# A change to a kernel

A Trainium2 kernel in raw Bass. Each change is traced through the code before it is run; then its result is given, and at the end why.

## The inputs

From the reference program:

~~~python
kernel_name = 'mk_flamingo_gated_d1_seqx_r4_38a899'
~~~

The reference program's inputs, by name, type and shape:

~~~text
x: float32 [8, 256, 256]
ctx_512: float32 [8, 256, 128]
g_xattn: float32 [1]
g_ffn: float32 [1]
L0_xattn_Wq: float32 [256, 256]
L0_xattn_bq: float32 [256]
L0_xattn_Wk: float32 [128, 256]
L0_xattn_bk: float32 [256]
L0_xattn_Wv: float32 [128, 256]
L0_xattn_bv: float32 [256]
L0_xattn_Wo: float32 [256, 256]
L0_xattn_bo: float32 [256]
L0_ffn_w1: float32 [8, 256, 704]
L0_ffn_w3: float32 [8, 256, 704]
L0_ffn_w2: float32 [8, 704, 256]
~~~

## The kernel

This version passes the check below. Parts that the changes do not touch are left out, as marked.

~~~python
from contextlib import ExitStack
import concourse.bass as bass
from concourse import mybir
F32 = mybir.dt.float32
BF16 = mybir.dt.bfloat16
ALU = mybir.AluOpType
ACT = mybir.ActivationFunctionType
AX_X = mybir.AxisListType.X
P = 128
EPS = 1e-5
PRIME = 32
PARTS = 3
Q_BLOCKS = (0, 0, 0, 1, 1, 2)
K_BLOCKS = (0, 1, 2, 0, 1, 0)
def gated_xattn_expert_ffn(nc, x, ctx_512, g_xattn, g_ffn, Wq, bq, Wk, bk, Wv, bv, Wo, bo,
                           w1, w3, w2, out):
    B, LQ, D = x.shape
    LKV, C = ctx_512.shape[1:]
    H = 16
    DK = D // H
    E, _, F = w1.shape
    TOK = LQ // E
    QT, KT, DT = LQ // P, LKV // P, D // P
# ... lines 24 to 26 left out
    HG = H // 4
    SLOT = P // 4
    ROWS = len(Q_BLOCKS) * DK
    MROWS = 2
    ERING = 8
    SCALE = float(DK) ** -0.5
    assert (QT, KT, DT, C, 2 * FR) == (2, 2, 2, P, P) and B % 2 == 0 and E % 2 == 0
    def shift(i, par, d):
        return i + (par + d) // 2, (par + d) % 2
    with ExitStack() as ctx:
        def sb(name, shape, dt=F32):
            return ctx.enter_context(nc.sbuf_tensor(name, shape, dt))
        def sem(name):
            return ctx.enter_context(nc.semaphore(name))
        ident = sb("ident", [P, P])
# ... lines 42 to 45 left out
        wq_sb = sb("wq_sb", [P, DT, 2, P])
        wk_sb = sb("wk_sb", [P, 2, P])
        wv_sb = sb("wv_sb", [P, D])
        wo_sb = sb("wo_sb", [P, DT, D])
        bq_sb = sb("bq_sb", [P, 2])
        bk_sb = sb("bk_sb", [P, 2])
# ... lines 52 to 54 left out
        bias_out = sb("bias_out", [P, D])
        gates = sb("gates", [P, 2])
        tanh_g = sb("tanh_g", [P, 2])
        x_in = sb("x_in", [P, QT, D])
        ctx_in = sb("ctx_in", [P, KT, C])
        bn1 = sb("bn1", [P, QT, 6])
        mv1 = sb("mv1", [P, QT, 2])
        ln1 = sb("ln1", [P, QT])
        rstd1 = sb("rstd1", [P, QT])
        xn = sb("xn", [P, QT, D])
        xT = sb("xT", [P, DT, LQ])
        cT = sb("cT", [P, LKV])
        q_parts = sb("q_parts", [P, PARTS, 2 * LQ], BF16)
        k_parts = sb("k_parts", [P, PARTS, 2 * LKV], BF16)
        q_rest = sb("q_rest", [P, 2 * LQ])
        k_rest = sb("k_rest", [P, 2 * LKV])
        q_st = sb("q_st", [P, 2, H * LQ], BF16)
        k_st = sb("k_st", [P, 2, H * LKV], BF16)
        v_sb = sb("v_sb", [P, 2, KT, H, SLOT])
        negmax = sb("negmax", [P, 2, QT, H // 2])
        mrow = sb("mrow", [H // 2, 2, MROWS, LQ], BF16)
        probs = sb("probs", [P, ERING, KT * LQ])
        u_sb = sb("u_sb", [P, HG, LQ])
        rden = sb("rden", [P, QT, H])
        attn = sb("attn", [P, QT, D])
        aT = sb("aT", [P, DT, LQ])
        x_res = sb("x_res", [P, QT, D])
        x1 = sb("x1", [P, QT, D])
        bn2 = sb("bn2", [P, QT, 6])
# ... lines 84 to 89 stand in the diff
        w13 = sb("w13", [P, 2, DT, 2 * F])
        w2_sb = sb("w2_sb", [P, 2, FT, D])
        x1_e = sb("x1_e", [P, 2, 2, D])
        silu = sb("silu", [P, 2, B * TOK])
        hid = sb("hid", [P, 2, FT, B * TOK])
        fin = sb("fin", [P, 2, 2, D])
        psum = ctx.enter_context(nc.psum_tensor("psum", [P, 8, 512], F32))
        sT_ps = [psum[:, i, :].rearrange("p (t q) -> p t q", t=KT) for i in (0, 1)]
        max_ps = [psum[:, i, :].rearrange("p (h k) -> p h k", h=2) for i in (2, 3)]
        u_ps = [psum[:, i, :] for i in (4, 5)]
        bank_a, bank_b = psum[:, 6, :], psum[:, 7, :]
# ... lines 101 to 105 left out
        perm_done = sem("perm_done")
# ... lines 107 to 109 left out
        bias_done = sem("bias_done")
# ... lines 111 to 113 left out
        ctx_loaded = sem("ctx_loaded")
        res_loaded = sem("res_loaded")
        bn1_done = sem("bn1_done")
# ... lines 117 to 122 stand in the diff
        cT_done = sem("cT_done")
        cT_ready = sem("cT_ready")
        q_done = sem("q_done")
        k_done = sem("k_done")
        v_done = sem("v_done")
        q_high = sem("q_high")
        k_high = sem("k_high")
        q_rest_done = sem("q_rest_done")
        k_rest_done = sem("k_rest_done")
        mid_done = sem("mid_done")
        q_parts_done = sem("q_parts_done")
        k_parts_done = sem("k_parts_done")
        v_ready = sem("v_ready")
        q_laid = [sem(f"q_laid{i}") for i in range(2)]
        k_laid = [sem(f"k_laid{i}") for i in range(2)]
# ... lines 138 to 141 left out
        m_parts = sem("m_parts")
# ... lines 143 to 145 left out
        pv_done = sem("pv_done")
        u_copied = sem("u_copied")
        uT_done = sem("uT_done")
        rden_done = sem("rden_done")
        attn_ready = sem("attn_ready")
        aT_done = sem("aT_done")
        aT_ready = sem("aT_ready")
        wo_done = sem("wo_done")
        res_ready = sem("res_ready")
        x1_ready = sem("x1_ready")
        x1_stored = sem("x1_stored")
        bn2_done = sem("bn2_done")
# ... lines 158 to 163 stand in the diff
        w13_in = [sem(f"w13_in{i}") for i in range(2)]
        w2_in = [sem(f"w2_in{i}") for i in range(2)]
        x1e_in = [sem(f"x1e_in{i}") for i in range(2)]
# ... lines 167 to 177 left out
        LAID = 16 * len(Q_BLOCKS)
        def settle(eng):
            eng.sem_inc(settled, 1)
        block = ctx.enter_context(nc.Block())
        @block.sync
        def _(sp):
            for s in primed:
                sp.sem_inc(s, PRIME)
            def load_rows(b):
                sp.wait_ge(xn_ready, PRIME + b)
                settle(sp)
                sp.dma_start(x_in[:], x[bass.ds(b, 1)].rearrange("a (t p) d -> p (a t) d", p=P))\
                    .then_inc(x_loaded, 16)
                sp.wait_ge(cT_done, PRIME + b)
                settle(sp)
                sp.dma_start(ctx_in[:], ctx_512[bass.ds(b, 1)].rearrange("a (t p) d -> p (a t) d", p=P))\
                    .then_inc(ctx_loaded, 16)
            def lay_out(i, par, st, blocks, parts, ready, laid):
                b = 2 * i + par
                sp.wait_ge(ready, PRIME + b + 1)
                settle(sp)
                sp.wait_ge(sT_done, PRIME + H * b - H)
# ... lines 200 to 202 left out
            def lay_k(i, par):
                lay_out(i, par, k_st, K_BLOCKS, k_parts, k_parts_done, k_laid)
            def lay_q(i, par):
                lay_out(i, par, q_st, Q_BLOCKS, q_parts, q_parts_done, q_laid)
            def lay_max(i, par, half):
                b = 2 * i + par
                sp.wait_ge(m_parts, 2 * b + half + 1)
                for r in range(MROWS):
                    sp.dma_start(q_st[ROWS + r:ROWS + r + 1, par, half * (H // 2) * LQ:(half + 1) * (H // 2) * LQ],
                                 mrow[:, half, r, :]).then_inc(m_laid[half], 16)
            def load_weights(e, par):
                for t, (w, c0) in enumerate(((w1, 0), (w3, FM * P))):
# ... lines 215 to 218 left out
                    sp.dma_start(w13[:, par, :, c1:c1 + FR], src[:, :, FM * P:F]).then_inc(w13_in[par], 16)
            def load_down(e, par):
                src = w2[bass.ds(e, 1)]
# ... lines 222 to 229 left out
            def store_out(e, par):
                sp.wait_ge(fin_done, PRIME + e + 1)
# ... lines 232 to 236 left out
            for dst, src in ((wq_nat[:], Wq.rearrange("(k p) n -> p k n", p=P)),
# ... lines 238 to 245 left out
                             (gates[:, 1:2], g_ffn.partition_broadcast(P))):
                sp.dma_start(dst, src, allow_slow_non_contiguous=True).then_inc(weights_in, 16)
            load_rows(1)
# ... lines 249 to 283 stand in the diff
            with sp.Fori(0, E // 2 - 1) as i:
                for par in range(2):
                    e = 2 * i + par
                    sp.wait_ge(gu_done, FT * (e + 1))
                    settle(sp)
                    load_weights(e + 2, par)
                    sp.wait_ge(down_done, PRIME + e + 1)
# ... lines 291 to 296 left out
            for par in range(2):
                sp.wait_ge(out_stored[par], PRIME + 32 * (E // 2))
        @block.gpsimd
        def _(pool):
            pool.memset(ident[:], 0.0).then_inc(ident_zero, 1)
# ... lines 302 to 304 left out
            pool.affine_select(out=ident[:], in_=ident[:], compare_op=ALU.not_equal, fill=1.0, base=0,
                               pattern=[[-1, P]], channel_multiplier=1).then_inc(consts_ready, 1)
# ... lines 307 to 360 stand in the diff
            act.activation(tanh_g[:], gates[:], ACT.Tanh).then_inc(tanh_done, 1)
            act.wait_ge(consts_ready, N_CONSTS)
            act.preload_act_table_set("natural_log_exp_and_others")
            def inv_std(b, mv, ln, rstd, stats_done, ln_done, rstd_done):
                act.wait_ge(stats_done, b + 1)
                act.activation(ln[:], mv[:, :, 1], ACT.Ln, bias=eps[:, 0:1]).then_inc(ln_done, 1)
                act.wait_ge(ln_done, b + 1)
                act.activation(rstd[:], ln[:], ACT.Exp, scale=-0.5).then_inc(rstd_done, 1)
            def inv_std1(b):
                inv_std(b, mv1, ln1, rstd1, stats1_done, ln1_done, rstd1_done)
            def inv_std2(b):
                inv_std(b, mv2, ln2, rstd2, stats2_done, ln2_done, rstd2_done)
# ... lines 373 to 379 stand in the diff
                act.activation(cT[:], bank_b[:, 0:LKV], ACT.Copy).then_inc(cT_ready, 1)
            def high(b, bank, bias, parts, done, high_done):
                act.wait_ge(done, PRIME + b + 1)
                for g in range(2):
                    last = act.activation(parts[:, 0, g * LQ:(g + 1) * LQ], bank[:, g * LQ:(g + 1) * LQ],
# ... lines 385 to 452 stand in the diff
                    act.wait_ge(hid_done, PRIME + FT * e + m - 1)
                    rows = P if m < FM else FR
                    act.activation(silu[0:rows, m % 2, :], psum[0:rows, m, 0:B * TOK], ACT.Silu)\
                       .then_inc(silu_done, 1)
            gates_of(0)
            with act.Fori(0, E // 2 - 1) as i:
# ... lines 459 to 462 left out
        def _(dve):
            def stats(b, src, bn, mv, bn_done, stats_done):
                for t in range(QT):
                    last = dve.bn_stats(bn[:, t, :], src[:, t, :])
                last.then_inc(bn_done, 1)
                dve.wait_ge(bn_done, b + 1)
                settle(dve)
                for t in range(QT):
                    last = dve.bn_aggr(mv[:, t, :], bn[:, t, :])
                last.then_inc(stats_done, 1)
            def stats1(b):
                dve.wait_ge(x_loaded, 16 * (b + 1))
                dve.wait_ge(xn_ready, PRIME + b)
                stats(b, x_in, bn1, mv1, bn1_done, stats1_done)
            def rest(b, bank, bias, parts, left, high_done, parts_done, rest_done):
                dve.wait_ge(high_done, b + 1)
                dve.wait_ge(parts_done, PRIME + b)
                for g in range(2):
                    cols = slice(g * LQ, (g + 1) * LQ)
                    last = dve.scalar_tensor_tensor(out=left[:, cols], in0=bank[:, cols], scalar=bias[:, g:g + 1],
# ... lines 483 to 491 stand in the diff
                if u % 8 == 0:
                    dve.wait_ge(mT_done, PRIME + 2 * b + half - 1)
                dve.tensor_reduce(negmax[:, half, t, 2 * pair:2 * pair + 2], max_ps[u % 2], AX_X, ALU.max,
                                  negate=True).then_inc(max_done, 1)
            def max_parts(b, half):
                bank = (bank_b, bank_a)[half]
                dve.wait_ge(mT_done, PRIME + 2 * b + half + 1)
                dve.wait_ge(m_laid[half], PRIME + 16 * MROWS * b)
                dve.tensor_copy(mrow[:, half, 0, :], bank[0:H // 2, 0:LQ]).then_inc(m_high, 1)
                dve.wait_ge(m_high, 2 * b + half + 1)
                dve.tensor_tensor(mrow[:, half, 1, :], bank[0:H // 2, 0:LQ], mrow[:, half, 0, :], ALU.subtract)\
                   .then_inc(m_parts, 1)
            dve.memset(v_sb[:].rearrange("p a t h c -> p (a t h c)"), 0.0).then_inc(pads_zero, 1)
# ... lines 505 to 507 left out
            dve.memset(v_sb[:, :, :, :, DK:DK + 1].rearrange("p a t h c -> p (a t h) c"), 1.0).then_inc(pads_zero, 1)
            stats1(0)
            dve.wait_ge(weights_in, 16 * N_WEIGHTS)
            for g in range(2):
                for k in range(DT):
                    dve.tensor_copy(wq_sb[:, k, g, :].rearrange("p (d h) -> p d h", d=DK),
                                    wq_nat[:, k, :].rearrange("p (h g d) -> p g d h", g=2, d=DK)[:, g])
                last = dve.tensor_copy(wk_sb[:, g, :].rearrange("p (d h) -> p d h", d=DK),
                                       wk_nat[:].rearrange("p (h g d) -> p g d h", g=2, d=DK)[:, g])
            last.then_inc(perm_done, 1)
            dve.wait_ge(consts_ready, N_CONSTS)
# ... lines 519 to 582 stand in the diff
                    if m == 0:
                        dve.wait_ge(down_done, PRIME + e - 1)
                    if m < FM:
                        dve.tensor_tensor(hid[:, par, m, :], silu[:, m % 2, :], psum[:, m, B * TOK:2 * B * TOK],
                                          ALU.mult).then_inc(hid_done, 1)
                    else:
                        dve.tensor_tensor(hid[0:FR, par, m, :], silu[0:FR, m % 2, :], psum[FR:P, m, 0:B * TOK],
                                          ALU.mult).then_inc(hid_done, 1)
            def finish(e, i, par):
# ... lines 592 to 594 left out
                dve.scalar_tensor_tensor(out=fin[:, par].rearrange("p n d -> p (n d)"), in0=down_ps[par],
                                         scalar=tanh_g[:, 1:2], in1=x1_e[:, par].rearrange("p n d -> p (n d)"),
                                         op0=ALU.mult, op1=ALU.add).then_inc(fin_done, 1)
# ... lines 598 to 607 left out
        def _(pe):
            pe.wait_ge(consts_ready, N_CONSTS)
            def transpose_ctx(b):
                pe.wait_ge(ctx_loaded, 16 * (b + 1))
# ... lines 612 to 640 stand in the diff
                last.then_inc(v_done, 1)
            def score_max(i, par, u):
                b = 2 * i + par
                half, pair, t = u // 8, u % 8 // 2, u % 2
                if u == 0:
                    pe.wait_ge(q_laid[par], LAID * (i + 1))
                    pe.wait_ge(k_laid[par], LAID * (i + 1))
                pe.wait_ge(max_done, PRIME + 16 * b + u - 1)
                for n in range(2):
                    h = half * (H // 2) + 2 * pair + n
                    last = pe.matmul(max_ps[u % 2][:, n, :], q_st[0:ROWS, par, h * LQ + t * P:h * LQ + (t + 1) * P],
                                     k_st[0:ROWS, par, h * LKV:(h + 1) * LKV], start=True, stop=True)
                last.then_inc(max_scores, 1)
            def transpose_max(b, half):
                pe.wait_ge(max_done, PRIME + 16 * b + 8 * (half + 1))
                for t in range(QT):
# ... lines 657 to 675 stand in the diff
            last.then_inc(bvo_done, 1)
# ... lines 677 to 690 stand in the diff
                        pe.wait_ge(m_laid[h // 8], PRIME + 16 * MROWS * (b + 1))
                    pe.wait_ge(exp_done, PRIME + H * b + h - 1)
                    for t in range(KT):
                        last = pe.matmul(sT_ps[h % 2][:, t, :],
# ... lines 695 to 803 stand in the diff
                tok = x2T[:].rearrange("p k (b q) -> p k b q", b=B)[:, :, :, bass.ds(e * TOK, TOK)]
                for m in range(FT):
                    pe.wait_ge(hid_done, PRIME + FT * e + m + 1 - FT)
                    for n in range(2 if m < FM else 1):
                        c = n * FM * P + m * P if m < FM else 2 * FM * P
                        for k in range(DT):
# ... lines 810 to 851 left out
~~~

## The check

Each version is built for the chip and then run in the instruction-level simulator with its race detector on. The run must end, and the outputs must be finite and agree with the reference within bounds. A version can fail by a data race, a semaphore race, a deadlock, NaN or inf, wrong values, a read of memory that it has not written, or a refusal by the build. The simulator fills memory that was never written with NaN and refuses most reads of bytes that still belong to an earlier tile.

## Change 1, to the kernel above

~~~diff
--- before.py
+++ after.py
@@ -84,6 +84,8 @@
         mv2 = sb("mv2", [P, QT, 2])
         ln2 = sb("ln2", [P, QT])
         rstd2 = sb("rstd2", [P, QT])
+        shift1 = sb("shift1", [P, QT])
+        shift2 = sb("shift2", [P, QT])
         x2n = sb("x2n", [P, QT, D])
         x2T = sb("x2T", [P, DT, B * LQ])
         x1_dram = nc.dram_tensor("x1_dram", (B, LQ, D), F32, kind="Internal").ap()
@@ -117,6 +119,7 @@
         stats1_done = sem("stats1_done")
         ln1_done = sem("ln1_done")
         rstd1_done = sem("rstd1_done")
+        shift1_done = sem("shift1_done")
         xn_ready = sem("xn_ready")
         xT_done = sem("xT_done")
         xT_ready = sem("xT_ready")
@@ -158,6 +161,7 @@
         stats2_done = sem("stats2_done")
         ln2_done = sem("ln2_done")
         rstd2_done = sem("rstd2_done")
+        shift2_done = sem("shift2_done")
         x2n_ready = sem("x2n_ready")
         x2T_done = sem("x2T_done")
         x2T_ready = sem("x2T_ready")
@@ -249,35 +253,39 @@
             lay_k(0, 0)
             lay_q(0, 0)
             lay_k(0, 1)
+            load_rows(2)
+            lay_max(0, 0, 0)
             lay_q(0, 1)
-            lay_max(0, 0, 0)
-            lay_max(0, 0, 1)
             for e in range(2):
                 load_weights(e, e)
                 load_down(e, e)
-            def step(i, par, project, maxima):
-                b = 2 * i + par
-                if project:
-                    load_rows(b + 2)
-                sp.dma_start(x_res[:], x[bass.ds(b, 1)].rearrange("a (t p) d -> p (a t) d", p=P))\
-                    .then_inc(res_loaded, 16)
-                if project:
-                    lay_k(i + 1, par)
-                if maxima:
-                    lay_max(*shift(i, par, 1), 0)
-                if project:
-                    lay_q(i + 1, par)
-                if maxima:
-                    lay_max(*shift(i, par, 1), 1)
+            def store_x1(b):
                 sp.wait_ge(x1_ready, b + 1)
                 settle(sp)
                 sp.dma_start(x1_dram[bass.ds(b, 1)].rearrange("a (t p) d -> p (a t) d", p=P), x1[:])\
                     .then_inc(x1_stored, 16)
-            with sp.Fori(0, B // 2 - 1) as i:
-                step(i, 0, True, True)
+            def step(i, par, project, maxima, tail=True, load=True):
+                b = 2 * i + par
+                lay_max(i, par, 1)
+                if maxima:
+                    lay_max(*shift(i, par, 1), 0)
+                if tail:
+                    store_x1(b - 1)
+                sp.dma_start(x_res[:], x[bass.ds(b, 1)].rearrange("a (t p) d -> p (a t) d", p=P))\
+                    .then_inc(res_loaded, 16)
+                if load:
+                    load_rows(b + 3)
+                if project:
+                    lay_k(i + 1, par)
+                    lay_q(i + 1, par)
+            step(0, 0, True, True, tail=False)
+            with sp.Fori(0, B // 2 - 2) as i:
                 step(i, 1, True, True)
-            step(B // 2 - 1, 0, False, True)
-            step(B // 2 - 1, 1, False, False)
+                step(i + 1, 0, True, True)
+            step(B // 2 - 2, 1, True, True, load=False)
+            step(B // 2 - 1, 0, False, True, load=False)
+            step(B // 2 - 1, 1, False, False, load=False)
+            store_x1(B - 1)
             sp.wait_ge(x1_stored, PRIME + 16 * B)
             for e in range(2):
                 load_x1(e, e)
@@ -307,54 +315,62 @@
             pool.wait_ge(consts_ready, N_CONSTS)
             pool.memset(k_st[ROWS:ROWS + MROWS, :, :].bitcast(mybir.dt.uint32), 0x3F803F80).then_inc(pads_done, 1)
             pool.wait_ge(pads_done, 1)
+            def norm(src, mv, rstd, moved, moved_done, count, dst):
+                pool.scalar_tensor_tensor(out=moved[:], in0=mv[:, :, 0], scalar=-1.0, in1=rstd[:],
+                                          op0=ALU.mult, op1=ALU.mult).then_inc(moved_done, 1)
+                pool.wait_ge(moved_done, count)
+                settle(pool)
+                for t in range(QT):
+                    last = pool.tensor_scalar(dst[:, t, :], src[:, t, :], rstd[:, t:t + 1], moved[:, t:t + 1],
+                                              ALU.mult, ALU.add)
+                return last
             def norm1(b):
                 pool.wait_ge(rstd1_done, b + 1)
                 pool.wait_ge(xT_done, PRIME + b)
                 settle(pool)
-                for t in range(QT):
-                    last = pool.tensor_scalar(xn[:, t, :], x_in[:, t, :], mv1[:, t, 0:1], rstd1[:, t:t + 1],
-                                              ALU.subtract, ALU.mult)
-                last.then_inc(xn_ready, 1)
+                norm(x_in, mv1, rstd1, shift1, shift1_done, b + 1, xn).then_inc(xn_ready, 1)
+            def norm2(b):
+                pool.wait_ge(rstd2_done, b + 1)
+                pool.wait_ge(x2T_done, PRIME + b)
+                settle(pool)
+                norm(x1, mv2, rstd2, shift2, shift2_done, b + 1, x2n).then_inc(x2n_ready, 1)
             def cut(n, b, parts, rest, rest_done, parts_done):
                 pool.wait_ge(rest_done, b + 1)
                 settle(pool)
-                pool.tensor_scalar(parts[:, 1, :], rest[:], 1.0, None, ALU.mult).then_inc(mid_done, 1)
+                pool.tensor_scalar(parts[:, 1, :], rest[:], 1.0, 0.0, ALU.mult, ALU.add).then_inc(mid_done, 1)
                 pool.wait_ge(mid_done, 2 * b + n + 1)
-                pool.tensor_tensor(parts[:, 2, :], rest[:], parts[:, 1, :], ALU.subtract).then_inc(parts_done, 1)
-            def cut_both(b):
-                cut(0, b, q_parts, q_rest, q_rest_done, q_parts_done)
-                cut(1, b, k_parts, k_rest, k_rest_done, k_parts_done)
-            norm1(0)
-            cut_both(0)
-            norm1(1)
-            pool.wait_ge(q_laid[0], LAID)
-            pool.wait_ge(k_laid[0], LAID)
-            cut_both(1)
-            def step(i, par, project):
-                b = 2 * i + par
+                settle(pool)
+                pool.scalar_tensor_tensor(out=parts[:, 2, :], in0=rest[:], scalar=1.0, in1=parts[:, 1, :],
+                                          op0=ALU.mult, op1=ALU.subtract).then_inc(parts_done, 1)
+            def cut_k(b):
+                cut(0, b, k_parts, k_rest, k_rest_done, k_parts_done)
+            def cut_q(b):
+                cut(1, b, q_parts, q_rest, q_rest_done, q_parts_done)
+            for b in range(2):
+                norm1(b)
+                cut_k(b)
+                cut_q(b)
+            def step(b, project, tail=True):
                 if project:
                     norm1(b + 2)
-                pool.wait_ge(res_loaded, 16 * (b + 1))
-                pool.wait_ge(bias_done, 1)
-                pool.tensor_tensor(x_res[:], x_res[:], bias_out[:].unsqueeze(1).to_broadcast([P, QT, D]), ALU.add)\
-                    .then_inc(res_ready, 1)
-                if project:
-                    ip, pp = shift(i, par, 1)
-                    pool.wait_ge(q_laid[pp], LAID * (ip + 1))
-                    pool.wait_ge(k_laid[pp], LAID * (ip + 1))
-                    cut_both(b + 2)
-                pool.wait_ge(rstd2_done, b + 1)
-                pool.wait_ge(x2T_done, PRIME + b)
-                settle(pool)
-                for t in range(QT):
-                    last = pool.tensor_scalar(x2n[:, t, :], x1[:, t, :], mv2[:, t, 0:1], rstd2[:, t:t + 1],
-                                              ALU.subtract, ALU.mult)
-                last.then_inc(x2n_ready, 1)
-            with pool.Fori(0, B // 2 - 1) as i:
-                step(i, 0, True)
-                step(i, 1, True)
-            step(B // 2 - 1, 0, False)
-            step(B // 2 - 1, 1, False)
+                    cut_k(b + 2)
+                if tail:
+                    pool.wait_ge(res_loaded, 16 * b)
+                    pool.wait_ge(bias_done, 1)
+                    pool.tensor_tensor(x_res[:], x_res[:], bias_out[:].unsqueeze(1).to_broadcast([P, QT, D]),
+                                       ALU.add).then_inc(res_ready, 1)
+                if project:
+                    cut_q(b + 2)
+                if tail:
+                    norm2(b - 1)
+            step(0, True, tail=False)
+            with pool.Fori(0, B // 2 - 2) as i:
+                step(2 * i + 1, True)
+                step(2 * i + 2, True)
+            step(B - 3, True)
+            step(B - 2, False)
+            step(B - 1, False)
+            step(B, False)
         @block.scalar
         def _(act):
             act.wait_ge(weights_in, 16 * N_WEIGHTS)
@@ -373,7 +389,7 @@
             def copy_xT(b):
                 act.wait_ge(xT_done, PRIME + b + 1)
                 act.wait_ge(q_done, PRIME + b)
-                act.activation(xT[:].rearrange("p k q -> p (k q)"), bank_a, ACT.Copy).then_inc(xT_ready, 1)
+                act.activation(xT[:].rearrange("p k q -> p (k q)"), bank_b, ACT.Copy).then_inc(xT_ready, 1)
             def copy_cT(b):
                 act.wait_ge(cT_done, PRIME + b + 1)
                 act.wait_ge(v_done, PRIME + b)
@@ -385,68 +401,78 @@
                                           ACT.Identity, bias=bias[:, g:g + 1])
                 last.then_inc(high_done, 1)
             def high_q(b):
-                high(b, bank_b, bq_sb, q_parts, q_done, q_high)
+                high(b, bank_a, bq_sb, q_parts, q_done, q_high)
             def high_k(b):
-                high(b, bank_a, bk_sb, k_parts, k_done, k_high)
+                high(b, bank_b, bk_sb, k_parts, k_done, k_high)
             def copy_v(b, par):
                 act.wait_ge(v_done, PRIME + b + 1)
                 act.activation(v_sb[:, par, :, :, 0:DK],
                                bank_a.rearrange("p (t h d) -> p t h d", t=KT, h=H), ACT.Copy).then_inc(v_ready, 1)
             for b in range(2):
+                copy_cT(b)
+                if b == 1:
+                    act.wait_ge(k_laid[0], LAID)
+                high_k(b)
                 inv_std1(b)
-                copy_cT(b)
                 copy_xT(b)
                 if b == 1:
                     act.wait_ge(q_laid[0], LAID)
-                    act.wait_ge(k_laid[0], LAID)
                 high_q(b)
-                high_k(b)
                 copy_v(b, b)
-            def step(i, par, project):
+            def copy_u(b, n):
+                act.wait_ge(pv_done, PRIME + HG * b + 2 * n + 2)
+                act.wait_ge(uT_done, PRIME + QT * b)
+                act.activation(u_sb[:, 2 * n:2 * n + 2, :].rearrange("p g q -> p (g q)"), u_ps[n],
+                               ACT.Copy).then_inc(u_copied, 1)
+            def copy_aT(b):
+                act.wait_ge(aT_done, PRIME + b + 1)
+                act.wait_ge(wo_done, PRIME + b)
+                act.activation(aT[:].rearrange("p k q -> p (k q)"), bank_b, ACT.Copy).then_inc(aT_ready, 1)
+            def copy_x2T(b):
+                act.wait_ge(x2T_done, PRIME + b + 1)
+                act.activation(x2T[:, :, bass.ds(b * LQ, LQ)], bank_b.rearrange("p (k q) -> p k q", k=DT),
+                               ACT.Copy).then_inc(x2T_ready, 1)
+            def step(i, par, project, tail=True):
                 b = 2 * i + par
                 ip, pp = shift(i, par, 1)
-                def exp(h):
+                for h in range(H):
                     act.wait_ge(sT_done, PRIME + H * b + h + 1)
                     if h % 4 == 0:
                         act.wait_ge(pv_done, PRIME + HG * b + h // 4 - 1)
                     act.activation(probs[:, h % ERING, :], sT_ps[h % 2].rearrange("p t q -> p (t q)"), ACT.Exp,
                                    scale=SCALE).then_inc(exp_done, 1)
-                def copy_u(n):
-                    act.wait_ge(pv_done, PRIME + HG * b + 2 * n + 2)
-                    act.wait_ge(uT_done, PRIME + QT * b)
-                    act.activation(u_sb[:, 2 * n:2 * n + 2, :].rearrange("p g q -> p (g q)"), u_ps[n],
-                                   ACT.Copy).then_inc(u_copied, 1)
-                for h in range(H):
-                    exp(h)
+                    if project and h == 0:
+                        inv_std1(b + 2)
                     if project and h == 1:
-                        inv_std1(b + 2)
-                    if project and h == 2:
                         copy_cT(b + 2)
-                    if project and h == 5:
+                    if project and h == 4:
+                        act.wait_ge(k_laid[pp], LAID * (ip + 1))
+                        high_k(b + 2)
+                    if project and h == 6:
                         copy_xT(b + 2)
-                    if project and h == 8:
+                    if project and h == 9:
                         act.wait_ge(q_laid[pp], LAID * (ip + 1))
                         high_q(b + 2)
-                    if project and h == 9:
-                        act.wait_ge(k_laid[pp], LAID * (ip + 1))
-                        high_k(b + 2)
-                    if h == 10:
-                        copy_u(0)
-                copy_u(1)
+                    if tail and h == 11:
+                        copy_aT(b - 1)
+                    if h == 12:
+                        copy_u(b, 0)
                 if project:
                     copy_v(b + 2, par)
-                act.wait_ge(aT_done, PRIME + b + 1)
-                act.wait_ge(wo_done, PRIME + b)
-                act.activation(aT[:].rearrange("p k q -> p (k q)"), bank_b, ACT.Copy).then_inc(aT_ready, 1)
-                inv_std2(b)
-                act.wait_ge(x2T_done, PRIME + b + 1)
-                act.activation(x2T[:, :, bass.ds(b * LQ, LQ)], bank_b.rearrange("p (k q) -> p k q", k=DT),
-                               ACT.Copy).then_inc(x2T_ready, 1)
-            with act.Fori(0, B // 2 - 1) as i:
-                step(i, 0, True)
+                copy_u(b, 1)
+                if tail:
+                    inv_std2(b - 1)
+                    copy_x2T(b - 1)
+            step(0, 0, True, tail=False)
+            with act.Fori(0, B // 2 - 2) as i:
                 step(i, 1, True)
+                step(i + 1, 0, True)
+            step(B // 2 - 2, 1, True)
             step(B // 2 - 1, 0, False)
             step(B // 2 - 1, 1, False)
+            copy_aT(B - 1)
+            inv_std2(B - 1)
+            copy_x2T(B - 1)
             def gates_of(e):
                 for m in range(FT):
                     act.wait_ge(gu_done, FT * e + m + 1)
@@ -483,9 +509,9 @@
                                                     in1=parts[:, 0, cols], op0=ALU.add, op1=ALU.subtract)
                 last.then_inc(rest_done, 1)
             def rest_q(b):
-                rest(b, bank_b, bq_sb, q_parts, q_rest, q_high, q_parts_done, q_rest_done)
+                rest(b, bank_a, bq_sb, q_parts, q_rest, q_high, q_parts_done, q_rest_done)
             def rest_k(b):
-                rest(b, bank_a, bk_sb, k_parts, k_rest, k_high, k_parts_done, k_rest_done)
+                rest(b, bank_b, bk_sb, k_parts, k_rest, k_high, k_parts_done, k_rest_done)
             def row_max(b, u):
                 half, pair, t = u // 8, u % 8 // 2, u % 2
                 dve.wait_ge(max_scores, 16 * b + u + 1)
@@ -519,64 +545,69 @@
             for k in range(DT):
                 last = dve.tensor_scalar(bv_wide[:, k, :], ones[:], bv_col[:, k:k + 1], None, ALU.mult)
             last.then_inc(bvw_done, 1)
-            rest_q(0)
             rest_k(0)
             stats1(1)
+            rest_q(0)
+            rest_k(1)
             rest_q(1)
-            rest_k(1)
             for u in range(16):
                 row_max(0, u)
-                if u % 8 == 7:
-                    max_parts(0, u // 8)
+                if u == 7:
+                    max_parts(0, 0)
             dve.wait_ge(bvo_done, 1)
             dve.tensor_tensor(bias_out[:], u_ps[0][:, 0:D], bo_row[:], ALU.add).then_inc(bvw_done, 1)
             dve.wait_ge(bvw_done, 2)
             dve.wait_ge(tanh_done, 1)
             dve.tensor_scalar(bias_out[:], bias_out[:], tanh_g[:, 0:1], None, ALU.mult).then_inc(bias_done, 1)
-            def step(i, par, project, maxima):
-                b = 2 * i + par
-                def divide(t):
-                    bank = (bank_b, bank_a)[t].rearrange("p (h c) -> p h c", h=H)
-                    dve.wait_ge(uT_done, PRIME + QT * b + t + 1)
-                    dve.reciprocal(rden[:, t, :], bank[:, :, DK]).then_inc(rden_done, 1)
-                    dve.wait_ge(rden_done, QT * b + t + 1)
-                    if t == 0:
-                        dve.wait_ge(aT_done, PRIME + b)
-                    dve.tensor_tensor(attn[:, t, :].rearrange("p (h d) -> p h d", h=H), bank[:, :, 0:DK],
-                                      rden[:, t, :].unsqueeze(2).to_broadcast([P, H, DK]), ALU.mult)\
-                       .then_inc(attn_ready, 1)
-                def residual():
-                    dve.wait_ge(wo_done, PRIME + b + 1)
-                    dve.wait_ge(res_ready, b + 1)
-                    dve.wait_ge(x1_stored, PRIME + 16 * b)
-                    dve.wait_ge(x2n_ready, PRIME + b)
-                    dve.scalar_tensor_tensor(out=x1[:].rearrange("p t d -> p (t d)"), in0=bank_a,
-                                             scalar=tanh_g[:, 0:1], in1=x_res[:].rearrange("p t d -> p (t d)"),
-                                             op0=ALU.mult, op1=ALU.add).then_inc(x1_ready, 1)
-                    dve.wait_ge(x1_ready, b + 1)
-                    stats(b, x1, bn2, mv2, bn2_done, stats2_done)
+            def divide(b, t):
+                bank = bank_a.rearrange("p (h c) -> p h c", h=H)
+                dve.wait_ge(uT_done, PRIME + QT * b + t + 1)
+                dve.reciprocal(rden[:, t, :], bank[:, :, DK]).then_inc(rden_done, 1)
+                dve.wait_ge(rden_done, QT * b + t + 1)
+                if t == 0:
+                    dve.wait_ge(aT_done, PRIME + b)
+                dve.tensor_tensor(attn[:, t, :].rearrange("p (h d) -> p h d", h=H), bank[:, :, 0:DK],
+                                  rden[:, t, :].unsqueeze(2).to_broadcast([P, H, DK]), ALU.mult)\
+                   .then_inc(attn_ready, 1)
+            def residual(b):
+                dve.wait_ge(wo_done, PRIME + b + 1)
+                dve.wait_ge(res_ready, b + 1)
+                dve.wait_ge(x1_stored, PRIME + 16 * b)
+                dve.wait_ge(x2n_ready, PRIME + b)
+                dve.scalar_tensor_tensor(out=x1[:].rearrange("p t d -> p (t d)"), in0=bank_a,
+                                         scalar=tanh_g[:, 0:1], in1=x_res[:].rearrange("p t d -> p (t d)"),
+                                         op0=ALU.mult, op1=ALU.add).then_inc(x1_ready, 1)
+                dve.wait_ge(x1_ready, b + 1)
+                stats(b, x1, bn2, mv2, bn2_done, stats2_done)
+            def step(b, project, maxima, tail=True):
+                max_parts(b, 1)
                 if project:
                     stats1(b + 2)
-                    rest_q(b + 2)
+                if tail:
+                    divide(b - 1, 0)
+                if project:
                     rest_k(b + 2)
+                if tail:
+                    divide(b - 1, 1)
                 for u in range(16):
                     if maxima:
                         row_max(b + 1, u)
-                        if u == 7:
-                            max_parts(b + 1, 0)
-                    if u == 7:
-                        divide(0)
-                    if u == 8:
-                        divide(1)
-                    if u == 10:
-                        residual()
-                if maxima:
-                    max_parts(b + 1, 1)
-            with dve.Fori(0, B // 2 - 1) as i:
-                step(i, 0, True, True)
-                step(i, 1, True, True)
-            step(B // 2 - 1, 0, False, True)
-            step(B // 2 - 1, 1, False, False)
+                    if project and u == 4:
+                        rest_q(b + 2)
+                    if maxima and u == 7:
+                        max_parts(b + 1, 0)
+                    if tail and u == 8:
+                        residual(b - 1)
+            step(0, True, True, tail=False)
+            with dve.Fori(0, B // 2 - 2) as i:
+                step(2 * i + 1, True, True)
+                step(2 * i + 2, True, True)
+            step(B - 3, True, True)
+            step(B - 2, False, True)
+            step(B - 1, False, False)
+            divide(B - 1, 0)
+            divide(B - 1, 1)
+            residual(B - 1)
             def hidden(e, par):
                 for m in range(FT):
                     dve.wait_ge(silu_done, FT * e + m + 1)
@@ -612,29 +643,27 @@
                 for t in range(KT):
                     last = pe.transpose(bank_b[:, t * P:(t + 1) * P], ctx_in[:, t, :], ident[:])
                 last.then_inc(cT_done, 1)
+            def project_k(b):
+                pe.wait_ge(cT_ready, b + 1)
+                for g in range(2):
+                    last = pe.matmul(bank_b[:, g * LKV:(g + 1) * LKV], wk_sb[:, g, :], cT[:], start=True, stop=True)
+                last.then_inc(k_done, 1)
             def transpose_x(b):
                 pe.wait_ge(xn_ready, PRIME + b + 1)
+                pe.wait_ge(k_rest_done, b + 1)
                 for k in range(DT):
                     for t in range(QT):
-                        last = pe.transpose(bank_a[:, k * LQ + t * P:k * LQ + (t + 1) * P],
+                        last = pe.transpose(bank_b[:, k * LQ + t * P:k * LQ + (t + 1) * P],
                                             xn[:, t, k * P:(k + 1) * P], ident[:])
                 last.then_inc(xT_done, 1)
-            def project_q(b):
+            def project_q(b, g):
                 pe.wait_ge(xT_ready, b + 1)
-                pe.wait_ge(cT_ready, b + 1)
-                for g in range(2):
-                    for k in range(DT):
-                        last = pe.matmul(bank_b[:, g * LQ:(g + 1) * LQ], wq_sb[:, k, g, :], xT[:, k, :],
-                                         start=(k == 0), stop=(k == DT - 1))
-                last.then_inc(q_done, 1)
-            def project_k(b):
-                pe.wait_ge(cT_ready, b + 1)
-                pe.wait_ge(xT_ready, b + 1)
-                for g in range(2):
-                    last = pe.matmul(bank_a[:, g * LKV:(g + 1) * LKV], wk_sb[:, g, :], cT[:], start=True, stop=True)
-                last.then_inc(k_done, 1)
+                for k in range(DT):
+                    last = pe.matmul(bank_a[:, g * LQ:(g + 1) * LQ], wq_sb[:, k, g, :], xT[:, k, :],
+                                     start=(k == 0), stop=(k == DT - 1))
+                if g == 1:
+                    last.then_inc(q_done, 1)
             def project_v(b):
-                pe.wait_ge(k_rest_done, b + 1)
                 for t in range(KT):
                     last = pe.matmul(bank_a[:, t * D:(t + 1) * D], cT[:, t * P:(t + 1) * P], wv_sb[:],
                                      start=True, stop=True)
@@ -657,19 +686,20 @@
                     last = pe.transpose((bank_b, bank_a)[half][0:H // 2, t * P:(t + 1) * P],
                                         negmax[:, half, t, :], ident[:])
                 last.then_inc(mT_done, 1)
-            transpose_ctx(0)
-            transpose_x(0)
-            pe.wait_ge(perm_done, 1)
-            project_q(0)
-            project_k(0)
-            project_v(0)
-            pe.wait_ge(q_rest_done, 1)
-            transpose_ctx(1)
-            pe.wait_ge(v_ready, 1)
-            transpose_x(1)
-            project_q(1)
-            project_k(1)
-            project_v(1)
+            for b in range(2):
+                if b == 1:
+                    pe.wait_ge(xT_ready, 1)
+                transpose_ctx(b)
+                if b == 0:
+                    pe.wait_ge(perm_done, 1)
+                project_k(b)
+                transpose_x(b)
+                if b == 1:
+                    pe.wait_ge(v_ready, 1)
+                project_q(b, 0)
+                project_q(b, 1)
+                pe.wait_ge(q_rest_done, b + 1)
+                project_v(b)
             pe.wait_ge(bvw_done, 1)
             for k in range(DT):
                 last = pe.matmul(u_ps[0][:, 0:D], bv_wide[:, k, :], wo_sb[:, k, :], start=(k == 0), stop=(k == DT - 1))
@@ -677,14 +707,38 @@
             for u in range(16):
                 score_max(0, 0, u)
                 if u == 7:
-                    pe.wait_ge(q_rest_done, 2)
+                    pe.wait_ge(xT_ready, 2)
                     transpose_max(0, 0)
-            pe.wait_ge(v_ready, 2)
-            transpose_max(0, 1)
             pe.wait_ge(pads_done, 1)
             pe.wait_ge(pads_zero, 4)
             pe.wait_ge(bias_done, 1)
-            def step(i, par, project, maxima):
+            def transpose_u(b, t):
+                pe.wait_ge(u_copied, PRIME + 2 * b + 2)
+                for g in range(HG):
+                    last = pe.transpose(bank_a[:, g * P:(g + 1) * P], u_sb[:, g, t * P:(t + 1) * P], ident[:])
+                last.then_inc(uT_done, 1)
+            def transpose_attn(b):
+                pe.wait_ge(attn_ready, QT * b + QT)
+                for k in range(DT):
+                    for t in range(QT):
+                        last = pe.transpose(bank_b[:, k * LQ + t * P:k * LQ + (t + 1) * P],
+                                            attn[:, t, k * P:(k + 1) * P], ident[:])
+                last.then_inc(aT_done, 1)
+            def project_out(b, t):
+                pe.wait_ge(aT_ready, b + 1)
+                for k in range(DT):
+                    last = pe.matmul(bank_a[:, t * D:(t + 1) * D], aT[:, k, t * P:(t + 1) * P],
+                                     wo_sb[:, k, :], start=(k == 0), stop=(k == DT - 1))
+                if t == QT - 1:
+                    last.then_inc(wo_done, 1)
+            def transpose_x2(b):
+                pe.wait_ge(x2n_ready, PRIME + b + 1)
+                for k in range(DT):
+                    for t in range(QT):
+                        last = pe.transpose(bank_b[:, k * LQ + t * P:k * LQ + (t + 1) * P],
+                                            x2n[:, t, k * P:(k + 1) * P], ident[:])
+                last.then_inc(x2T_done, 1)
+            def step(i, par, project, maxima, tail=True, projected=True):
                 b = 2 * i + par
                 def score(h):
                     if h % 8 == 0:
@@ -695,109 +749,135 @@
                                          k_st[0:ROWS + MROWS, par, h * LKV + t * P:h * LKV + (t + 1) * P],
                                          q_st[0:ROWS + MROWS, par, h * LQ:(h + 1) * LQ], start=True, stop=True)
                     last.then_inc(sT_done, 1)
-                def values(g):
+                def values(g, t):
                     if g == 0:
                         pe.wait_ge(v_ready, b + 1)
                     pe.wait_ge(exp_done, PRIME + H * b + 4 * g + 4)
                     if g % 2 == 0:
                         pe.wait_ge(u_copied, PRIME + 2 * b + g // 2 - 1)
-                    for t in range(KT):
-                        for n in range(4):
-                            h = 4 * g + n
-                            last = pe.matmul(u_ps[g // 2][SLOT * n:SLOT * (n + 1), g % 2 * LQ:(g % 2 + 1) * LQ],
-                                             v_sb[:, par, t, h, :], probs[:, h % ERING, t * LQ:(t + 1) * LQ],
-                                             start=(t == 0), stop=(t == KT - 1))
-                    last.then_inc(pv_done, 1)
+                    for n in range(4):
+                        h = 4 * g + n
+                        last = pe.matmul(u_ps[g // 2][SLOT * n:SLOT * (n + 1), g % 2 * LQ:(g % 2 + 1) * LQ],
+                                         v_sb[:, par, t, h, :], probs[:, h % ERING, t * LQ:(t + 1) * LQ],
+                                         start=(t == 0), stop=(t == KT - 1))
+                    if t == KT - 1:
+                        last.then_inc(pv_done, 1)
                 def maxi(u):
                     if maxima:
                         score_max(*shift(i, par, 1), u)
-                def transpose_u(t):
-                    pe.wait_ge(u_copied, PRIME + 2 * b + 2)
-                    for g in range(HG):
-                        last = pe.transpose((bank_b, bank_a)[t][:, g * P:(g + 1) * P],
-                                            u_sb[:, g, t * P:(t + 1) * P], ident[:])
-                    last.then_inc(uT_done, 1)
+                if projected:
+                    pe.wait_ge(v_ready, b + 2)
+                else:
+                    pe.wait_ge(x1_ready, b - 1)
+                transpose_max(b, 1)
                 score(0)
                 score(1)
                 if project:
-                    pe.wait_ge(x2T_ready, PRIME + b)
                     pe.wait_ge(m_parts, 2 * b + 1)
+                    pe.wait_ge(x2T_ready, PRIME + b - 1)
                     transpose_ctx(b + 2)
-                for h in range(2, 6):
-                    score(h)
-                values(0)
-                if project:
+                score(2)
+                if tail:
                     pe.wait_ge(m_parts, 2 * b + 2)
+                    transpose_u(b - 1, 0)
+                score(3)
+                if project:
+                    project_k(b + 2)
+                score(4)
+                score(5)
+                values(0, 0)
+                if tail:
+                    pe.wait_ge(attn_ready, QT * b - 1)
+                    transpose_u(b - 1, 1)
+                score(6)
+                values(0, 1)
+                if project:
                     transpose_x(b + 2)
-                for h in range(6, 9):
-                    score(h)
-                if project:
-                    project_q(b + 2)
+                score(7)
+                maxi(0)
+                score(8)
+                maxi(1)
+                if project:
+                    if tail:
+                        pe.wait_ge(attn_ready, QT * b)
+                    else:
+                        pe.wait_ge(m_parts, 2 * b + 2)
+                    project_q(b + 2, 0)
+                maxi(2)
                 score(9)
-                values(1)
-                if project:
-                    project_k(b + 2)
-                maxi(0)
-                for h in range(10, 13):
-                    score(h)
-                    maxi(h - 9)
-                score(13)
-                values(2)
+                values(1, 0)
+                maxi(3)
+                score(10)
+                values(1, 1)
                 maxi(4)
-                for h in range(14, 16):
-                    score(h)
-                    maxi(h - 9)
-                values(3)
+                if project:
+                    project_q(b + 2, 1)
+                maxi(5)
+                score(11)
+                maxi(6)
+                if tail:
+                    if project:
+                        pe.wait_ge(xT_ready, b + 3)
+                    else:
+                        pe.wait_ge(x2T_ready, PRIME + b - 1)
+                    transpose_attn(b - 1)
+                score(12)
                 maxi(7)
-                if maxima:
+                if tail:
                     if project:
                         pe.wait_ge(q_rest_done, b + 3)
+                    project_out(b - 1, 0)
+                score(13)
+                if maxima:
+                    if tail:
+                        pe.wait_ge(aT_ready, b)
                     else:
-                        pe.wait_ge(x2T_ready, PRIME + b)
+                        pe.wait_ge(xT_ready, b + 3)
                     transpose_max(b + 1, 0)
-                if project:
+                if tail:
+                    project_out(b - 1, 1)
+                maxi(8)
+                values(2, 0)
+                score(14)
+                maxi(9)
+                values(2, 1)
+                score(15)
+                maxi(10)
+                if project:
+                    if tail:
+                        pe.wait_ge(x1_ready, b)
+                    else:
+                        pe.wait_ge(q_rest_done, b + 3)
                     project_v(b + 2)
-                if maxima:
-                    pe.wait_ge(m_parts, 2 * b + 3)
-                else:
-                    pe.wait_ge(x2T_ready, PRIME + b)
-                transpose_u(0)
-                maxi(8)
-                if project:
-                    pe.wait_ge(v_ready, b + 3)
-                elif maxima:
-                    pe.wait_ge(m_parts, 2 * b + 2)
-                transpose_u(1)
-                maxi(9)
-                pe.wait_ge(attn_ready, QT * b + QT)
-                for k in range(DT):
-                    for t in range(QT):
-                        last = pe.transpose(bank_b[:, k * LQ + t * P:k * LQ + (t + 1) * P],
-                                            attn[:, t, k * P:(k + 1) * P], ident[:])
-                last.then_inc(aT_done, 1)
-                maxi(10)
-                pe.wait_ge(aT_ready, b + 1)
-                for t in range(QT):
-                    for k in range(DT):
-                        last = pe.matmul(bank_a[:, t * D:(t + 1) * D], aT[:, k, t * P:(t + 1) * P],
-                                         wo_sb[:, k, :], start=(k == 0), stop=(k == DT - 1))
-                last.then_inc(wo_done, 1)
-                for u in range(11, 16):
-                    maxi(u)
-                pe.wait_ge(x2n_ready, PRIME + b + 1)
-                for k in range(DT):
-                    for t in range(QT):
-                        last = pe.transpose(bank_b[:, k * LQ + t * P:k * LQ + (t + 1) * P],
-                                            x2n[:, t, k * P:(k + 1) * P], ident[:])
-                last.then_inc(x2T_done, 1)
-                if maxima:
-                    pe.wait_ge(x1_ready, b + 1)
-                    transpose_max(b + 1, 1)
-            with pe.Fori(0, B // 2 - 1) as i:
-                step(i, 0, True, True)
+                maxi(11)
+                values(3, 0)
+                maxi(12)
+                values(3, 1)
+                maxi(13)
+                maxi(14)
+                if tail:
+                    if maxima:
+                        pe.wait_ge(m_parts, 2 * b + 3)
+                    else:
+                        pe.wait_ge(aT_ready, b)
+                    transpose_x2(b - 1)
+                maxi(15)
+            step(0, 0, True, True, tail=False)
+            with pe.Fori(0, B // 2 - 2) as i:
                 step(i, 1, True, True)
+                step(i + 1, 0, True, True)
+            step(B // 2 - 2, 1, True, True)
             step(B // 2 - 1, 0, False, True)
-            step(B // 2 - 1, 1, False, False)
+            step(B // 2 - 1, 1, False, False, projected=False)
+            pe.wait_ge(x1_ready, B - 1)
+            transpose_u(B - 1, 0)
+            pe.wait_ge(attn_ready, QT * B - 1)
+            transpose_u(B - 1, 1)
+            pe.wait_ge(x2T_ready, PRIME + B - 1)
+            transpose_attn(B - 1)
+            for t in range(QT):
+                project_out(B - 1, t)
+            transpose_x2(B - 1)
             pe.wait_ge(x2T_ready, PRIME + B)
             def gate_up(e, i, par):
                 pe.wait_ge(w13_in[par], 64 * (i + 1))
~~~

### Trace

1. The diff in order.
   - Tensors and semaphores: `shift1`, `shift2` ([P,2] fp32), `shift1_done`, `shift2_done`.
   - Sync: `step` is rotated so that the tail of batch b-1 (`store_x1`) runs in step b. `load_rows` runs three batches ahead, and `lay_max(i, par, 1)` moves to the head of the step.
   - Pool: `norm` computes `in * rstd + moved`. `cut` uses `scalar_tensor_tensor`, with k now n=0 and q n=1. The residual add and `norm2` handle b-1.
   - Scalar: `copy_xT` and `high_k` read `bank_b`, and `high_q` reads `bank_a`. Copies move between exps, and `copy_v(b + 2, par)` now precedes `copy_u(b, 1)`.
   - Vector: `rest_k` reads bank_b and `rest_q` reads bank_a. `divide` uses bank_a for both t, and `max_parts(b, 1)` opens the step.
   - PE: projections, values and output projection are split and interleaved. The bank waits are rewritten.

2. `norm`: who writes `moved` before it is read? `scalar_tensor_tensor(out=moved[:]...)` increments `moved_done`, and `pool.wait_ge(moved_done, count)` precedes the `tensor_scalar` reads. Count is b+1, with one increment per batch for each of shift1 and shift2. Rewriting `shift1` for b+1 follows `xT_done >= PRIME + b + 1`, whose transposes followed `xn_ready`, so the older reads are over. All operands are in SBUF, which suits Pool, an engine without PSUM access.

3. `cut`: `mid_done` is waited at `2*b+n+1`. For b=0, k raises it to 1 and q to 2; for b=1, 3 and 4. The Pool order k, q matches n=0, 1. The direct wait on `k_laid`/`q_laid` is gone from Pool. Could `parts[:,1]` be overwritten while batch b-1 is being laid out? Scalar's `act.wait_ge(k_laid[pp], LAID * (ip + 1))` precedes `high_k`, then `k_high` → `rest_k` → `k_rest_done` → `cut_k`. The chain carries the wait, and the same holds for q.

4. Prologue on bank_b: `transpose_ctx(0)`, then `project_k(0)` after `cT_ready >= 1`, then `transpose_x(0)` after `k_rest_done >= 1`. `rest_k` itself waited on `k_high`, so both readers are finished. `transpose_ctx(1)` waits on `xT_ready >= 1`. Bank_a: `project_q(0)`, then `project_v(0)` after `q_rest_done >= 1`, then `project_q(1)` after `v_ready >= 1`. `transpose_max(0,0)` waits on `xT_ready >= 2`. Every reuse is ordered.

5. Could the prologue stall? Sync issues `lay_k(0,0)`, `lay_q(0,0)`, `lay_k(0,1)`, `load_rows(2)`, `lay_max(0,0,0)`, `lay_q(0,1)`. `lay_max` needs `m_parts >= 1`, hence row_max 0 to 7, which need only q_laid[0] and k_laid[0] plus the earlier projections. `load_rows(2)` needs xn_ready and cT_done of 34, both reached by batch 1. Nothing there needs `q_laid[1]`, so it proceeds.

6. PE `step(0)`, with no tail: `v_ready >= 2`, then `transpose_max(0,1)` on bank_a; scores 0 and 1; `m_parts >= 1`, then `transpose_ctx(2)`; `project_k(2)`; scores 4 and 5; values(0,0); and so on. Vector runs `max_parts(0,1)`, `stats1(2)`, `rest_k(2)`, then row_max. `rest_q(2)` after u=4 needs `high_q(2)`, which follows exp(9). PE issues score(9) and `project_q(2,1)` before maxi(7), the first request needing row_max 5. No cycle appears. `score(8)` needs m_laid[1], fed by `lay_max(0,0,1)` after `m_parts >= 2`.

7. `probs` ring: exp(8) waits for `pv_done >= PRIME + 1`, met by values(0,1). Exp(12) waits for PRIME+2, met by values(1,1), which precedes score(12) on PE. Slots 0 to 3 and 4 to 7 are each free before reuse.

8. `copy_v(b + 2, par)` writes `v_sb[:, par, :, :, 0:DK]`, the same par half that batch b's `values` read as `v_sb[:, par, t, h, :]`. Does anything hold it until `values(3, ·)` has finished? Before the change the order was `copy_u(1)`, whose wait is `pv_done >= PRIME + HG*b + 4`, and then `copy_v`. That wait covered all four groups. Now the order is:
   `if project: copy_v(b + 2, par)` and then `copy_u(b, 1)`.
   `copy_v` waits only on `v_done >= PRIME + b + 3` for batch b+2.

9. Where does PE raise that `v_done`? In step b the order is `score(15)`, `maxi(10)`, `project_v(b + 2)`, `maxi(11)`, `values(3, 0)`, `maxi(12)`, `values(3, 1)`. `project_v` therefore precedes both parts of values(3). The Trainium skill says PE matmuls start and complete in program order, so `v_done` proves values 0 to 2 finished but says nothing about values(3).

10. Do Scalar's other waits help? For b=0 they are exp(12): `pv_done >= 34`; `copy_u(0,0)`: `pv_done >= 34`; exp(15): `sT_done >= 48`. None reaches 36, the count after values(3,1). In the other direction, `values(3,0)` waits on `exp_done >= 48`, raised by exp(15) before `copy_v`, so it is not ordered against `copy_v` either. For b=0, after exp(15) and `v_done >= 35`, Scalar overwrites heads 12 to 15 of `v_sb[:, 0]` with batch 2's V while PE reads them for batch 0. The engines run independently, so this is an unordered write against a read. It repeats in every step with `project` set, since each calls both sides.

11. Could something else delay the copy? `copy_v` also needs bank_a's V, finished at `project_v`. Only score_max 11 to 13 and the values themselves sit behind it on PE. The two accesses are close in time, so wrong values are possible as well.

12. Remaining places, briefly. `divide(b-1, 1)` on bank_a: PE waits for `attn_ready >= QT*b - 1` before the second `transpose_u`, and for `QT*b` before `project_q`. `project_out` waits on `q_rest_done`, and `project_v` on `x1_ready >= b`. `x_res` is reloaded after `store_x1(b-1)`, which follows the residual that read it. `transpose_x2` follows `m_parts >= 2b+3`. These hold.

13. The forecast: space grows by a few bytes per partition, and no deadlock or operand fault is visible in the printed lines. The fault met first is the write of `v_sb[:, par]` by `copy_v(b + 2, par)` against `values(3, ·)` of batch b. The old order of `copy_u(1)` ahead of `copy_v` supplied the missing `pv_done` wait. The race detector should report a data race in `v_sb`, already in step 0. Wrong values would be the consequence.

Verdict before the run: it fails with a data race (chance of passing: 5 in 100).

### Result

The version was refused by the build.

~~~text
ValueError: I-544: Engine Pool is invalid for TensorScalarPtr instruction. Must be DVE. A scalar_tensor_tensor runs only on the Vector engine (DVE), and the compiler refuses the program. Use nc.vector.scalar_tensor_tensor
  line 307, in gated_xattn_expert_ffn: @block.gpsimd
  line 350, in _: norm1(b)
  line 331, in norm1: norm(x_in, mv1, rstd1, shift1, shift1_done, b + 1, xn).then_inc(xn_ready, 1)
  line 319, in norm: pool.scalar_tensor_tensor(out=moved[:], in0=mv[:, :, 0], scalar=-1.0, in1=rstd[:],
~~~

## Trying a fix

The build refuses `pool.scalar_tensor_tensor`, which runs only on the Vector engine. The chain is line 350 `norm1(b)`, line 331 `norm(x_in, ...)`, line 319, the new write of `moved`. `norm2` shares that call, and `cut` holds a second one, put in place of an accepted `tensor_tensor`. Step 2 checked only memory. Pool must get mean times rstd from `tensor_tensor`, then subtract it: `x * rstd - mean * rstd` is the same normalisation. This keeps the work on Pool, with its semaphores. The refusal also hides the race of steps 8 to 10: `copy_v(b + 2, par)` does not wait for `values(3, 1)`. Putting `copy_u(b, 1)` first supplies `pv_done >= PRIME + HG * b + 4` again.

~~~diff
--- before.py
+++ after.py
@@ -317,11 +317,10 @@
             pool.wait_ge(pads_done, 1)
             def norm(src, mv, rstd, moved, moved_done, count, dst):
-                pool.scalar_tensor_tensor(out=moved[:], in0=mv[:, :, 0], scalar=-1.0, in1=rstd[:],
-                                          op0=ALU.mult, op1=ALU.mult).then_inc(moved_done, 1)
+                pool.tensor_tensor(moved[:], mv[:, :, 0], rstd[:], ALU.mult).then_inc(moved_done, 1)
                 pool.wait_ge(moved_done, count)
                 settle(pool)
                 for t in range(QT):
                     last = pool.tensor_scalar(dst[:, t, :], src[:, t, :], rstd[:, t:t + 1], moved[:, t:t + 1],
-                                              ALU.mult, ALU.add)
+                                              ALU.mult, ALU.subtract)
                 return last
             def norm1(b):
@@ -341,6 +340,5 @@
                 pool.wait_ge(mid_done, 2 * b + n + 1)
                 settle(pool)
-                pool.scalar_tensor_tensor(out=parts[:, 2, :], in0=rest[:], scalar=1.0, in1=parts[:, 1, :],
-                                          op0=ALU.mult, op1=ALU.subtract).then_inc(parts_done, 1)
+                pool.tensor_tensor(parts[:, 2, :], rest[:], parts[:, 1, :], ALU.subtract).then_inc(parts_done, 1)
             def cut_k(b):
                 cut(0, b, k_parts, k_rest, k_rest_done, k_parts_done)
@@ -458,7 +456,7 @@
                     if h == 12:
                         copy_u(b, 0)
+                copy_u(b, 1)
                 if project:
                     copy_v(b + 2, par)
-                copy_u(b, 1)
                 if tail:
                     inv_std2(b - 1)
~~~

Both refused calls become `tensor_tensor`, and every semaphore keeps its one increment. `copy_u(b, 1)` now holds `copy_v` until `values(3, 1)` is done. No cycle follows: PE needs that batch's `v_ready` only in the next step, and `transpose_x2(b - 1)` stands after `values(3, 1)`. No tensor or semaphore is added. The remaining risk is another race or stall in the rewritten bank order, or in lines left out; the printed waits appear to cover each reuse. Chance of passing: 82 in 100.

The patched version passed the check.

The run confirms that the build accepts the patched calls and that the whole passes the check; it was not run on a chip. The patch cures the refusal. No run tested the `copy_u` and `copy_v` swap alone; it gives up V's copy ahead of `copy_u(b, 1)`. "Step 2 checked only memory" is false: it also checked `moved_done`. "only in the next step" is too: `values(0, 0)` waits again two steps on. "Both refused calls" goes beyond the message, which names only the call in `norm`. "Pool must get mean times rstd" is too strong: the kernel before the change normalised with `ALU.subtract, ALU.mult` and without that product.

## Why change 1 failed

The deciding rule comes from the build's message: `scalar_tensor_tensor` belongs to the Vector engine, wherever its operands lie. Before the change Pool was safe because its normalisation and `cut` used `tensor_scalar` and `tensor_tensor`. The refusal of `cut`'s call was never shown alone, since the build stopped at `norm`.

On a chip. The build refuses this version, so no program exists and nothing reaches a chip.

The trace in hindsight. Step 2 went wrong. It checked the order on `moved_done` and closed legality with "All operands are in SBUF, which suits Pool". That tests the operands' memory; whether Pool can run the instruction was assumed. Step 3 examined `cut` for ordering only, and step 13's "no deadlock or operand fault is visible" repeats the miss. Step 13 was also wrong that the `v_sb` write is the fault met first and that the race detector would report it: the build refused the program before any simulation.

The printed code gave a warning. The earlier kernel's printed Pool arithmetic used `tensor_scalar` and `tensor_tensor`, while its printed `scalar_tensor_tensor` calls stood on `dve`. The diff even replaced a working Pool `tensor_tensor` with it in `cut`.

Step 11 is loose: `maxi(13)` comes after `values(3, 1)`, so only `maxi(11)` and `maxi(12)` delay those values.

The race of steps 8 to 10 follows from the printed waits: 34 against the needed 36 for b=0. No run showed it, since the build stopped first and the patched version already has `copy_u(b, 1)` ahead of `copy_v(b + 2, par)`.

To carry over. When a change gives an engine an instruction kind that it did not issue before, check that this engine may run that instruction, separately from whether its operands lie in memory the engine can reach. Here `scalar_tensor_tensor` moved onto Pool, and the builder accepts it on the Vector engine only.
